# A change to a kernel

A Trainium2 kernel in raw Bass. Each change is traced through the code before it is run; then its result is given, and at the end why.

## The inputs

From the reference program:

~~~python
kernel_name = 'mk_adaln_attn_ffn_d1_seqx_r8_b8c92d'
~~~

The reference program's inputs, by name, type and shape:

~~~text
x: float32 [128, 32, 512]
cond_128: float32 [128, 128]
fside_S_0: float32 [32]
L0_cond_W0: float32 [128, 128]
L0_cond_b0: float32 [128]
L0_cond_W1: float32 [128, 128]
L0_cond_b1: float32 [128]
L0_cond_W2: float32 [128, 8]
L0_cond_b2: float32 [8]
L0_cond_weight: float32 [8, 32, 32, 1]
L0_cond_bias_k: float32 [8, 32]
L0_attn_in_proj_w: float32 [10304, 512]
L0_attn_conv_weight: float32 [6144, 4]
L0_attn_conv_bias: float32 [6144]
L0_attn_dt_bias: float32 [64]
L0_attn_A_log: float32 [64]
L0_attn_D: float32 [64]
L0_attn_norm_weight: float32 [4096]
L0_attn_out_proj_w: float32 [512, 4096]
L0_cond2_weight: float32 [32, 8, 9]
L0_cond2_c_weight: float32 [32, 128]
L0_ffn_qweight: int32 [8, 512, 16]
L0_ffn_lut4: float32 [512, 16]
L0_ffn_lut8: float32 [512, 256]
L0_ffn_bias: float32 [512]
~~~

## The kernel

This version passes the check below. Parts that the changes do not touch are left out, as marked.

~~~python
from contextlib import ExitStack
import concourse.bass as bass
from concourse import mybir
F32 = mybir.dt.float32
F32R = mybir.dt.float32r
I32 = mybir.dt.int32
U8 = mybir.dt.uint8
ALU = mybir.AluOpType
ACT = mybir.ActivationFunctionType
AX = mybir.AxisListType
ds = bass.ds
P = 128
NB, L, DM = 128, 32, 512
TOK = NB * L
BLK = 512
NBLK = TOK // BLK
TT = BLK // P
BT = P // L
KC = DM // P
H, HP, NS, G = 64, 64, 128, 8
INNER = H * HP
GN = G * NS
CONV = INNER + 2 * GN
HG = H // G
GI = INNER // G
CT = GI // P
# ... lines 27 to 31 left out
NIT = G * NBLK
# ... lines 33 to 35 left out
R = 4
NQ = (KW - 1 + R - 1) // R + 1
# ... lines 38 to 40 left out
NCBQ = KW * R
# ... lines 42 to 45 left out
NCV = 2 + CT
NPJ_ALL = NCV + CT
NWC = NCV + CT + KC
SEGB = TT * HG * L // 512
# ... lines 50 to 66 left out
class Places:
    def __init__(self, nc, at, end):
        self.nc, self.at, self.end = nc, at, end
    def take(self, name, shape, dt=F32):
        self.at = (self.at + 31) // 32 * 32
        t = self.nc.alloc_sbuf_tensor_at(name, shape, dt, offset=self.at)
# ... lines 73 to 79 left out
        self.at = (self.at + 31) // 32 * 32
# ... lines 81 to 88 left out
def weight_rows(a, n, g):
    if n >= NPJ_ALL:
        return a["L0_attn_out_proj_w"].rearrange("(m r) i -> r m i", r=R)[n - NPJ_ALL, :, ds(g * GI, GI)]
    first = ([2 * INNER + g * NS, 2 * INNER + GN + g * NS] + [INNER + g * GI + c * P for c in range(CT)]
             + [g * GI + c * P for c in range(CT)])
    return a["L0_attn_in_proj_w"][ds(first[n], P), :]
def mix_part(nc, a, sh, ctx):
    def sem(name):
        return ctx.enter_context(nc.semaphore(name))
    sb = Places(nc, sh.stage_at, sh.wot_at).take
# ... lines 99 to 124 left out
    ht = [Places(nc, sh.gy_at, sh.gy_at + HT_BYTES).take("ht_out", [P, 2, KC, BLK], F32R), sh.ht]
    over_segr = Places(nc, sh.segr_at, sh.segr_at + 4 * 2 * TT * HG * L)
    leaf = [over_segr.take(f"leaf4_{n}", [P, DM]) for n in range(3)]
    sp_e = over_segr.take("sp_e", [P, 2 * TT * H])
    raw = [nc.alloc_sbuf_tensor_at(f"raw{n}", [P, DM], F32, offset=TOP + 4 * DM * (2 * n + 1)) for n in range(NPJ_ALL)]
# ... lines 130 to 142 left out
    p_mlp, p_wdt = sh.bank[4:6]
    p_h = sh.bank[2:4] + sh.bank[0:2]
    p_agg = sh.bank[0:2]
    p_dt = sh.bank[6:8]
# ... lines 147 to 151 left out
    s_exp = sem("s1_experts_loaded")
# ... lines 153 to 185 left out
    sh.s_mixed = s_lo
    sh.s_turned = s_wps
# ... lines 188 to 193 left out
    def high_of(n):
        if n < NPJ_ALL:
            return sh.wt[:, n, 0, :, :].rearrange("p k c -> p (k c)"), sh.bank[TURN[n]][:, :]
        k = n - NPJ_ALL
        return sh.wot[:, 0, :, k * P:(k + 1) * P], sh.bank[TURN[n]][:, :].rearrange("p (c d) -> p c d", c=CT)
# ... lines 199 to 203 left out
    def copy_block(copy, c, lo, hi):
        rows = slice(c * L, (c + 1) * L)
# ... lines 206 to 209 left out
    def act_copy(act):
        return lambda dst, src: act.activation(dst, src, ACT.Copy)
    def by_position(plane):
        return plane.rearrange("p t (w s k) -> p t w k s", s=8, k=4)
    def sync_part(sp):
# ... lines 215 to 221 left out
        def load_x(j, u):
            sp.dma_start(xb[u][:, :, :], x_blk[ds(j, 1)].rearrange("o p t d -> p (o t) d")).then_inc(s_x[u], 16)
        for n in range(5):
            sp.dma_start(raw_chunk(n), weight_rows(a, n, 0)).then_inc(s_rawin[n], 16)
        for u in range(2):
            sp.sem_inc(s_hst[u], 16)
# ... lines 228 to 236 left out
        for s in range(R):
# ... lines 238 to 297 left out
    def tensor_part(pe):
        def turn(n):
# ... lines 300 to 305 left out
            for k in range(KC):
                ins = pe.transpose(sh.bank[TURN[n]][:, k * P:(k + 1) * P], raw_chunk(n)[:, k * P:(k + 1) * P], sh.ident[:, :])
# ... lines 308 to 335 left out
        pe.wait_ge(s_exp, 32)
# ... lines 337 to 446 left out
    def scalar_part(act):
        act.dma_start(cw[:, :], a["L0_cond2_c_weight"]).then_inc(s_cond, 16)
        act.dma_start(b2[:, :], a["L0_cond_b2"].partition_broadcast(NB)).then_inc(s_net[2], 16)
        act.dma_start(bias_k[:, :], a["L0_cond_bias_k"]).then_inc(s_exp, 16)
        act.dma_start(experts[:, :], a["L0_cond_weight"].rearrange("k o i u -> k (o i u)")).then_inc(s_exp, 16)
# ... lines 452 to 454 left out
        def weight_high(n):
            act.wait_ge(s_wps, n + 1)
            dst, src = high_of(n)
            act.activation(dst, src, ACT.Copy).then_inc(s_whi, 1)
# ... lines 459 to 478 left out
        act.activation(sh.mask_gtr[:, :], sh.mask_gt[:, :], ACT.Copy).then_inc(s_neg, 1)
# ... lines 480 to 496 left out
        def high(j, k):
# ... lines 498 to 500 left out
            act.activation(ht[j % 2][:, 0, k, :], p_h[k][:, :], ACT.Copy).then_inc(s_hi, 1)
        def low_plane(b):
            act.activation(sh.low_bits[:, b, :, :].rearrange("p t (w k s) -> p t w k s", s=8, k=4), by_position(bits[:, b, :, :]),
                           ACT.Copy).then_inc(s_plane, 1)
        for jj in range(NBLK // 2):
# ... lines 506 to 519 left out
            else:
                act.wait_ge(s_pe, 9)
                act.activation(wdt_t[:, 0, :, :].rearrange("p k h -> p (k h)"), p_wdt[:, 0:KC * H], ACT.Copy).then_inc(s_act, 1)
# ... lines 523 to 526 left out
                act.activation(sh.mask0[:, :, :].rearrange("p t (w k s) -> p t w k s", s=8, k=4), by_position(bits[:, 0, :, :]), ACT.Copy,
# ... lines 528 to 542 left out
            if jj == 2:
                act.wait_ge(s_bits, 4)
                act.activation(sh.hi[:, :, :].rearrange("p t (w k s) -> p t w k s", s=8, k=4), by_position(bits[:, 4, :, :]),
                               ACT.Copy).then_inc(s_plane, 1)
# ... lines 547 to 560 left out
    def vector_part(dve):
# ... lines 562 to 569 left out
        def make_lut_differences(lut):
            pair = lut[:, :, :].rearrange("p t (c u) -> p t c u", u=2).bitcast(I32)
            dve.tensor_tensor(pair[:, :, :, 1], pair[:, :, :, 1], pair[:, :, :, 0], ALU.bitwise_xor).then_inc(s_lutx, 1)
# ... lines 573 to 585 left out
        dve.sem_inc(s_lo, KC)
# ... lines 587 to 596 left out
        dve.tensor_scalar(att[:, :], att[:, :], erec[:, :], None, ALU.mult).then_inc(s_dve, 1)
# ... lines 598 to 629 left out
        dve.tensor_reduce(sh.mask_le[:, :], sh.mask_cb[:, :].rearrange("p (c l) -> p l c", l=L), axis=AX.X,
# ... lines 631 to 657 left out
        def decode(jj):
            def pair(n, dst, done=0):
                if NW4 * jj + done:
                    dve.wait_ge(s_w4, NW4 * jj + done)
                dve.tensor_scalar(dst.bitcast(I32), sh.mask0[:, jj, :], lut4[:, jj, 2 * n + 1:2 * n + 2].bitcast(I32),
                                  lut4[:, jj, 2 * n:2 * n + 1].bitcast(I32), ALU.bitwise_and, ALU.bitwise_xor).then_inc(s_w4, 1)
            def join(b, dst, src, done):
                if jj == 0:
                    dve.wait_ge(s_plane, b + 1)
                dve.wait_ge(s_w4, NW4 * jj + done)
                dve.copy_predicated(dst, sh.low_bits[:, b, jj, :], src).then_inc(s_w4, 1)
# ... lines 669 to 673 left out
            la, (lb, lc, ld) = w4[:, jj, :], [x[:, :] for x in leaf]
            pair(0, la)
            pair(1, lb)
# ... lines 677 to 680 left out
            pair(2, lc)
# ... lines 682 to 685 left out
            join(1, la, lb, 2)
            pair(3, ld)
            next_low(1)
            pair(4, lb, 4)
            join(1, lc, ld, 5)
            pair(5, ld, 7)
            next_low(2)
            join(2, la, lc, 7)
# ... lines 694 to 697 left out
            pair(6, lc, 9)
            join(1, lb, ld, 8)
            if jj < OT - 1:
                next_low(3)
            pair(7, ld, 11)
# ... lines 703 to 705 left out
            join(1, lc, ld, 12)
            if jj == 2:
                dve.wait_ge(s_neg, 3)
                dve.tensor_scalar(sh.neg_a[:, :], sh.neg_a[:, :], -1.0, None, ALU.mult).then_inc(s_neg, 1)
            join(2, lb, lc, 13)
            if jj < OT - 1:
                next_low(5)
            join(3, la, lb, 14)
# ... lines 714 to 725 left out
def attend_part(nc, a, sh, ctx):
    def sem(name):
        return ctx.enter_context(nc.semaphore(name))
    place = Places(nc, next_place(nc), RAW_AT)
    sb = place.take
    sh.stage_at = place.at
    stage = [sb(f"stage{n}", [P, DM]) for n in range(NSTAGE)]
    wt, ht, acc = sh.wt, sh.ht, sh.acc
    sh.wot_at = place.at
    wot = sb("wot", [P, 2, CT, DM], F32R)
    sh.wnext_at = place.at
    wnext = sb("wnext", [P, 2, 2, DM], F32R)
    cvw = sb("cvw", [P, NCV, TAPS])
    cvb = sb("cvb", [P, NCV])
    dsk = sb("dsk", [P, CT])
    nw = sb("nw", [P, CT])
    xc, z, y = sh.xc, sh.z, sh.y
    adt = sb("adt", [P, TT, HG])
    adts = sb("adts", [P, 2, TT * HG], F32R)
    rv = sb("rv", [P, TT])
    r = sb("r", [P, TT])
    here = sb("here", [P, DM], U8)
    warm = sb("warm", [P, 1])
    ssum = sb("ssum", [P, TT])
    gy_at = sh.gy_at = place.skip_to_line_of(sh.wot_at)
    gy = sb("gy", [P, CT, 2, BLK], F32R)
    sh.segr_at = place.skip_to_line_of(sh.mask_gtr_at)
# ... lines 753 to 763 stand in the diff
    bank = sh.bank
    XT, SEG, CB, OUT, SSQ, NEXT = (4, 5, 6, 7), (4, 5), 3, (5, 6, 7, 4), 3, (5, 6)
    scanned = sh.low_banks
    s_raw = [sem(f"s2_raw{u}") for u in range(2)]
    s_nps = sem("s2_nps")
    s_nhi = sem("s2_nhi")
    s_nlo = sem("s2_nlo")
    s_nst = sem("s2_nst")
    s_wt = [sem(f"s2_wt{n}") for n in range(NCV + CT)]
    s_wot = sem("s2_wot")
    sh.s_wt, sh.s_wot = s_wt, s_wot
    s_cvp = sem("s2_conv_params")
    s_dnp = sem("s2_d_norm_params")
    s_ht = sem("s2_ht")
    s_accin = sem("s2_accin")
    s_xin = [sem(f"s2_xin{t}") for t in range(TT)]
    s_xsort = sem("s2_x_sorted")
    s_accst = sh.s_accst
    s_proj = sem("s2_proj")
    s_tap = sem("s2_tap")
    s_cvstep = sem("s2_cvstep")
    s_conv = sem("s2_conv")
    s_silu = sem("s2_silu")
    s_z = sem("s2_z")
    s_adt = sem("s2_adt")
    s_segr = sem("s2_segr")
    s_seg = sem("s2_seg")
    s_exp = sem("s2_exp")
    s_xt = sem("s2_xt")
# ... lines 793 to 799 stand in the diff
    s_uhi = sem("s2_uhi")
    s_ulo = sem("s2_ulo")
    s_sq = sem("s2_sq")
    s_sqsum = sem("s2_sqsum")
    s_sqturn = sem("s2_squares_turned")
    s_ssq = sem("s2_ssq")
    s_rv = sem("s2_rv")
    s_r = sem("s2_r")
    s_out = sem("s2_out")
    s_acc = sem("s2_acc")
    s_w8 = sem("s2_w8")
    s_w8go = sem("s2_w8_operands_ready")
    NCP, NDP = 6, 3
    NPJ = NCV + CT
    cw = a["L0_attn_conv_weight"]
    cb = a["L0_attn_conv_bias"].rearrange("(c o) -> c o", o=1)
    d_v = a["L0_attn_D"].rearrange("(g c u) -> u g c", g=G, u=2)
    nw_v = a["L0_attn_norm_weight"].rearrange("(g c p) -> g p c", g=G, p=P)
    def load_conv_params(g, queue):
        for lo, n, c0 in ((0, 1, INNER + g * NS), (1, 1, INNER + GN + g * NS), (2, CT, g * GI)):
            queue.dma_start(cvw[:, lo:lo + n, :], cw[ds(c0, n * P), :].rearrange("(c p) k -> p c k", p=P)).then_inc(s_cvp, 16)
            queue.dma_start(cvb[:, lo:lo + n], cb[ds(c0, n * P), :].rearrange("(c p) o -> p (c o)", p=P)).then_inc(s_cvp, 16)
    def first_params(sp):
        sp.sem_inc(s_accst, 16)
        sp.sem_inc(s_ht, 16)
        load_conv_params(0, sp)
        load_d_norm(0, sp)
    sh.first_params = first_params
    def load_d_norm(g, queue):
        for u in range(2):
            queue.dma_start(dsk[u * HP:(u + 1) * HP, :], d_v[u, ds(g, 1), :].to_broadcast([HP, CT])).then_inc(s_dnp, 16)
        queue.dma_start(nw[:, :], nw_v[ds(g, 1)].rearrange("o p c -> p (o c)")).then_inc(s_dnp, 16)
    def sync_part(sp):
# ... lines 833 to 841 left out
        def step(g, j, last, first=False):
# ... lines 843 to 853 left out
            if turn:
                for n in range(NPJ - 1):
                    sp.wait_ge(s_proj, NPJ * it + n + 1)
                    sp.dma_start(wt[:, n, :, :, :].rearrange("p a k n -> p (a k n)").bitcast(F32),
                                 sh.wt_d[ds(g, 1), n].rearrange("o p n -> p (o n)")).then_inc(s_wt[n], 16)
                    if n == NCV:
                        sp.wait_ge(s_conv, NCV * (it + 1))
                        load_conv_params(nxt, sp)
            if over:
                sp.wait_ge(s_proj, NPJ * it + 7)
                sp.dma_start(sh.w4_nat[:, :, :].rearrange("p t i -> p (t i)"), sh.w4_d).then_inc(sh.s_w, 16)
                x2p_v = sh.acc_d.rearrange("(j b i) (s m) -> j s i b m", b=BLK // L, i=L, s=R)
                for h in range(2):
                    bs = slice(h * BLK // L // 2, (h + 1) * BLK // L // 2)
                    for s in range(R):
                        sp.dma_start(sh.x2p0[s * L:(s + 1) * L, bs, 1:1 + P], x2p_v[0, s, :, bs, :]).then_inc(sh.s_x2p[0][h], 16)
                sp.dma_start(sh.x2_0[:, :, :, :].rearrange("p t r m -> p t (r m)"), acc_v[0]).then_inc(sh.s_x2[0], 16)
            if not last:
                sp.wait_ge(s_nlo, 2 * it + 2)
                for u, n in enumerate(next_chunks(j)):
                    sp.dma_start(sh.wt_d[ds(g, 1), n].rearrange("o p n -> p (o n)"),
# ... lines 875 to 880 left out
                    sp.wait_ge(s_ulo, CT * it + t + 1)
                    sp.dma_start(z[:, t, :], x_v[j, :, t, :]).then_inc(s_xin[t], 16)
            if over:
                sp.dma_start(sh.ctx_all[:, :], sh.ctxb_d.rearrange("b o -> (b o)").partition_broadcast(P)).then_inc(sh.s_par, 16)
                sp.dma_start(sh.bias[:, :], a["L0_ffn_bias"].partition_broadcast(P)).then_inc(sh.s_par, 16)
            if turn:
                n = NPJ - 1
                sp.wait_ge(s_nst, 32 * it + 64)
                sp.dma_start(wt[:, n, :, :, :].rearrange("p a k n -> p (a k n)").bitcast(F32),
                             sh.wt_d[ds(g, 1), n].rearrange("o p n -> p (o n)")).then_inc(s_wt[n], 16)
                sp.wait_ge(s_u, CT * (it + 1))
                load_d_norm(nxt, sp)
                sp.wait_ge(s_out, TT * (it + 1))
                for k in range(KC):
                    sp.dma_start(wot[:, :, :, k * P:(k + 1) * P].rearrange("p a c n -> p (a c) n").bitcast(F32),
                                 sh.wt_d[ds(g, 1), NPJ + k].rearrange("o p (a n) -> p (o a) n", n=P)).then_inc(s_wot, 16)
            sp.wait_ge(s_acc, TT * it + 2 * TT)
            sp.dma_start(acc_v[j], acc[:, :, :]).then_inc(s_accst, 16)
        sp.sem_inc(s_nst, 32)
        sp.wait_ge(sh.s_turned, NWC)
        for j in range(NBLK):
            step(0, j, False, first=True)
        with sp.Fori(1, G - 1) as g:
            for j in range(NBLK):
                step(g, j, False)
        for j in range(NBLK):
# ... lines 907 to 922 stand in the diff
        v = sh.gmask[:, :].rearrange("p (q o) -> p q o", o=CG)
        for n, (base, step, cm) in enumerate(((0, -CG, 1), (CG - 1, CG, -1))):
            pool.wait_ge(sh.s_mask, n + 2)
            pool.affine_select(out=v, in_=v, compare_op=ALU.is_ge, fill=0.0, base=base,
# ... lines 927 to 937 stand in the diff
                for r_out in range(R):
                    k = R * q + s - r_out
                    if 0 <= k < KW:
                        pool.tensor_tensor(sh.cbq[rows, q, r_out, :].rearrange("p (g o) -> p g o", o=CG),
                                           sh.cbn[rows, :, k].unsqueeze(1).to_broadcast([L, L // CG, CG]), same,
# ... lines 943 to 953 stand in the diff
        root(NIT - 1)
    def tensor_part(pe):
        def attend(g, j, prepare):
            it = NBLK * g + j
            def project(n):
                pe.wait_ge(s_wt[n], 16 * g + 16)
                pb = bank[PROJ_BANK[n]]
                for q, (l, rr) in enumerate(PASSES):
                    for k in range(KC):
                        ins = pe.matmul(pb[:, :], wt[:, n, l, k, :], ht[:, rr, k, :],
                                        start=(q == 0 and k == 0), stop=(q == 2 and k == KC - 1))
                ins.then_inc(s_proj, 1)
            def turn_x(t):
                for c in range(CT):
                    ins = pe.transpose(bank[XT[t]][:, c * P:(c + 1) * P], xc[:, 2 + c, t * P:(t + 1) * P], sh.ident[:, :])
                ins.then_inc(s_xt, 1)
            def scan(c):
                for t in range(TT):
                    for u in range(2):
                        h = 2 * c + u
                        for b in range(BT):
                            rows = slice(b * L, (b + 1) * L)
                            ins = pe.matmul(scanned[u * HP:(u + 1) * HP, b, (c * TT + t) * L:(c * TT + t + 1) * L],
                                            dtx[rows, t, h * HP:(h + 1) * HP], m[rows, t, h, :], start=True, stop=True)
                return ins
            pe.wait_ge(s_ht, 16 * it + 16)
            for n in range(NCV):
                if n == 0:
                    pe.wait_ge(s_y, CT * it + CT)
                elif n >= 3:
                    pe.wait_ge(s_conv, NCV * it + n - 2)
                project(n)
            pe.wait_ge(s_wot, 16 * KC * g + 16 * KC)
            pe.wait_ge(s_silu, NCV * it + 2)
            pe.wait_ge(s_rv, it + 1)
            for t in range(TT):
                for b in range(BT):
                    cols = slice(t * P + b * L, t * P + (b + 1) * L)
                    ins = pe.matmul(bank[CB][b * L:(b + 1) * L, t * L:(t + 1) * L], xc[:, 0, cols], xc[:, 1, cols],
                                    start=True, stop=True)
            ins.then_inc(s_cb, 1)
            pe.wait_ge(s_segr, 2 * it + 4)
            pe.wait_ge(s_acc, TT * it + TT)
            for q in range(SEGB):
                for half in range(2):
                    ins = pe.matmul(bank[SEG[q]][:, :], sh.mask_gtr[:, :],
                                    segr[:, half, q * 2 * HG:(q + 1) * 2 * HG, :].rearrange("p h l -> p (h l)"),
                                    start=(half == 0), stop=(half == 1))
                ins.then_inc(s_seg, 1)
            for c in range(CT - 2):
                pe.wait_ge(s_conv, NCV * it + 4 + c)
                project(NCV + c)
            pe.wait_ge(s_silu, NCV * it + NCV)
            pe.wait_ge(s_exp, SEGB * it + SEGB)
            for t in range(TT):
                turn_x(t)
            pe.wait_ge(s_conv, NCV * it + NCV)
            project(NCV + CT - 2)
            for u in range(2 if prepare else 0):
                pe.wait_ge(s_raw[u], 16 * it + 16)
                pe.wait_ge(s_dtx, TT * it + 2 + u)
# ... lines 1015 to 1021 stand in the diff
                ins = scan(c)
            ins.then_inc(s_yp, 1)
            project(NCV + CT - 1)
            if prepare:
                pe.wait_ge(s_nlo, 2 * it + 2)
            for c in range(CT):
                if c == CT - 1:
                    pe.wait_ge(s_y, CT * it + 2 * CT)
                    pe.wait_ge(s_sqsum, (CT - 1) * (it + 1))
                    for t in range(TT):
                        ins = pe.transpose(bank[SSQ][:, t * P:(t + 1) * P], y[:, 0, t * P:(t + 1) * P], sh.ident[:, :])
                    ins.then_inc(s_sqturn, 1)
                pe.wait_ge(s_ulo, CT * it + c + 1)
                for t in range(TT):
                    if c == 0 and OUT[t] == PROJ_BANK[NCV + CT - 1]:
                        pe.wait_ge(s_z, CT * it + 2 * CT)
                    for q, (l, rr) in enumerate(PASSES):
                        ins = pe.matmul(bank[OUT[t]][:, :], gy[:, c, l, t * P:(t + 1) * P], wot[:, rr, c, :],
                                        start=(c == 0 and q == 0), stop=(c == CT - 1 and q == 2))
                    if c == CT - 1:
                        ins.then_inc(s_out, 1)
        with pe.Fori(0, G - 1) as g:
            with pe.Fori(0, NBLK) as j:
                attend(g, j, True)
        with pe.Fori(0, NBLK) as j:
            attend(G - 1, j, False)
        pe.wait_ge(s_y, CT * NIT + CT)
        pe.wait_ge(sh.s_cbq, NCBQ)
        pe.wait_ge(sh.s_halo, 2)
        pe.wait_ge(sh.s_x2p[0][0], 16 * R)
        for t in range(2):
            conv2(pe, bank[t], sh.x2p0, sh.cbq, t).then_inc(sh.s_cv, 1)
    def scalar_part(act):
        def attend(g, j, prepare, first=False):
            it = NBLK * g + j
            def silu(n):
                act.wait_ge(s_conv, NCV * it + n + 1)
                act.activation(xc[:, n, :], xc[:, n, :], ACT.Silu).then_inc(s_silu, 1)
            def gate(c):
                act.wait_ge(s_proj, NPJ * it + NCV + c + 1)
                act.activation(z[:, c, :], bank[PROJ_BANK[NCV + c]][:, :], ACT.Silu).then_inc(s_z, 1)
            def skip(c):
                act.activation(xc[:, 2 + c, :], xc[:, 2 + c, :], ACT.Copy, scale=dsk[:, c:c + 1]).then_inc(s_skip, 1)
            def high(c):
                act.wait_ge(s_u, CT * it + c + 1)
                act.activation(gy[:, c, 0, :], z[:, c, :], ACT.Copy).then_inc(s_uhi, 1)
                act.activation(y[:, c, :], y[:, c, :], ACT.Square).then_inc(s_sq, 1)
            act.activation(warm[:, :], sh.ones[:, 0:1], ACT.Silu)
            for n in range(NCV):
                act.wait_ge(s_proj, NPJ * it + n + 1)
                if n == 0:
                    act.wait_ge(s_cvp, 16 * NCP * g + 16 * NCP)
                act.activation(xc[:, n, :], bank[PROJ_BANK[n]][:, :], ACT.Identity, bias=cvb[:, n:n + 1],
                               scale=cvw[:, n, TAPS - 1:TAPS]).then_inc(s_tap, 1)
                if 0 < n < NCV - 1:
                    silu(n - 1)
            for q in range(SEGB):
                act.wait_ge(s_seg, SEGB * it + SEGB + q + 1)
                act.activation(decay[:, 2 * q:2 * q + 2, :, :].rearrange("p t h l -> p (t h l)"),
                               bank[SEG[q]][:, :], ACT.Exp).then_inc(s_exp, 1)
            silu(NCV - 2)
# ... lines 1083 to 1090 stand in the diff
            for u in range(2 if prepare else 0):
                act.wait_ge(s_nps, 2 * it + u + 1)
                act.wait_ge(s_nst, 32 * it + 32)
                act.activation(wnext[:, u, 0, :], bank[NEXT[u]][:, :], ACT.Copy).then_inc(s_nhi, 1)
            skip(2)
            skip(3)
            high(0)
            high(1)
            gate(3)
            high(2)
            high(3)
            act.wait_ge(s_sqturn, it + 1)
            act.wait_ge(s_rv, it + 1)
            for t in range(TT):
                ins = act.activation(bank[SSQ][:, t * P:(t + 1) * P], bank[SSQ][:, t * P:(t + 1) * P], ACT.Copy, accum_out=ssum[:, t:t + 1])
            ins.then_inc(s_ssq, 1)
            if first:
                act.wait_ge(s_accst, 16 * it + 16)
                for t in range(TT):
                    act.wait_ge(s_xin[t], 16 * it + 16)
                    act.activation(acc[:, t, :].rearrange("p (r m) -> p r m", r=R), z[:, t, :].rearrange("p (m r) -> p r m", r=R),
                                   ACT.Copy).then_inc(s_xsort, 1)
        with act.Fori(0, NBLK) as j:
            attend(0, j, True, first=True)
        with act.Fori(1, G - 1) as g:
            with act.Fori(0, NBLK) as j:
                attend(g, j, True)
        with act.Fori(0, NBLK) as j:
            attend(G - 1, j, False)
    def vector_part(dve):
        lut8 = sh.lut8[:, :, :].rearrange("p t c -> p (t c)").bitcast(I32)
        la, lb, lc, ld = (x[:, :] for x in leaf)
        def attend(wt_tile, gl, j, prepare, first=False):
            g = G // OT * wt_tile + gl
            it = NBLK * g + j
            def w8_step(done):
                dve.wait_ge(s_w8, NW8 * it + done + 1)
            def pair(n, dst, done):
                w8_step(done)
                dve.tensor_scalar(dst.bitcast(I32), sh.mask0[:, wt_tile, :], lut8[:, ds(NLOW * it + 2 * n + 1, 1)],
                                  lut8[:, ds(NLOW * it + 2 * n, 1)], ALU.bitwise_and, ALU.bitwise_xor).then_inc(s_w8, 1)
            def join(b, dst, src, done=None):
                if done is not None:
                    w8_step(done)
                    dve.sem_inc(s_w8go, 1)
                dve.copy_predicated(dst, sh.low_bits[:, b, wt_tile, :], src).then_inc(s_w8, 1)
            def find_here(done):
                w8_step(done)
                dve.tensor_scalar(here[:, :], sh.hi[:, wt_tile, :], sh.code_no[:, ds(NBLK * gl + j, 1)], None,
                                  ALU.is_equal).then_inc(s_w8, 1)
            dve.wait_ge(s_segr, 2 * it + 2)
            dve.tensor_tensor(adt[:, :, :], sh.dt[:, ds(TT * j, TT), ds(HG * g, HG)],
                              sh.neg_a[:, ds(HG * g, HG)].unsqueeze(1).to_broadcast([P, TT, HG]), ALU.mult).then_inc(s_adt, 1)
            dve.wait_ge(s_adt, 4 * it + 1)
            dve.tensor_scalar(adt[:, :, :], adt[:, :, :], DECAY_FLOOR, None, ALU.max).then_inc(s_adt, 1)
            dve.wait_ge(s_adt, 4 * it + 2)
            adt_v = adt[:, :, :].rearrange("p t h -> p (t h)")
# ... lines 1148 to 1160 stand in the diff
                    dst = xc[:, n, :].rearrange("p (b l) -> p b l", l=L)[:, :, k:L]
                    ins = dve.scalar_tensor_tensor(dst, src, cvw[:, n, TAPS - 1 - k:TAPS - k], dst, ALU.mult, ALU.add)
                    if k < TAPS - 1:
                        ins.then_inc(s_cvstep, 1)
                        dve.wait_ge(s_cvstep, (TAPS - 2) * (NCV * it + n) + k)
                ins.then_inc(s_conv, 1)
                if n == 2:
                    pair(0, la, 0)
                elif n == 3:
                    pair(1, lb, 0)
                elif n == 4:
                    pair(2, lc, 0)
                elif n == 5:
                    pair(3, ld, 0)
# ... lines 1175 to 1200 stand in the diff
                                  ALU.subtract).then_inc(s_nlo, 1)
            def low(c):
                dve.wait_ge(s_uhi, CT * it + c + 1)
                dve.tensor_tensor(gy[:, c, 1, :], z[:, c, :], gy[:, c, 0, :].bitcast(F32), ALU.subtract).then_inc(s_ulo, 1)
            def by_residue(plane):
                return plane.rearrange("p (t b l) -> p b t l", t=TT, l=L)
            for c in range(CT):
                if c == 0:
                    dve.wait_ge(s_yp, it + 1)
                    dve.wait_ge(s_dnp, 16 * NDP * g + 16 * NDP)
                dve.wait_ge(s_skip, CT * it + c + 1)
                dve.tensor_tensor(by_residue(y[:, c, :]), by_residue(xc[:, 2 + c, :]),
                                  scanned[:, :, c * P:(c + 1) * P].rearrange("p b (t l) -> p b t l", l=L),
                                  ALU.add).then_inc(s_y, 1)
                dve.wait_ge(s_z, CT * it + CT + c + 1)
                dve.wait_ge(s_y, CT * it + CT + c + 1)
                dve.scalar_tensor_tensor(z[:, c, :], z[:, c, :], nw[:, c:c + 1], y[:, c, :], ALU.mult, ALU.mult).then_inc(s_u, 1)
                if c > 0:
                    low(c - 1)
            def add_squares(c):
                dve.wait_ge(s_sq, CT * it + c + 1)
                if c > 1:
                    dve.wait_ge(s_sqsum, (CT - 1) * it + c - 1)
# ... lines 1224 to 1242 stand in the diff
            for t in range(TT):
                dve.wait_ge(s_out, TT * it + t + 1)
                if first:
                    dve.wait_ge(s_xsort, TT * it + t + 1)
                dve.scalar_tensor_tensor(acc[:, t, :], bank[OUT[t]][:, :], r[:, t:t + 1], acc[:, t, :],
                                         ALU.mult, ALU.add).then_inc(s_acc, 1)
        with dve.Fori(0, NBLK) as j:
            attend(0, 0, j, True, first=True)
        with dve.Fori(0, NBLK) as j:
            attend(0, 1, j, True)
        for wt_tile in range(1, OT):
            with dve.Fori(0, G // OT - (wt_tile == OT - 1)) as gl:
                with dve.Fori(0, NBLK) as j:
                    attend(wt_tile, gl, j, True)
        with dve.Fori(0, NBLK) as j:
            attend(OT - 1, G // OT - 1, j, False)
    def open_gpsimd(pool):
        pool.sem_inc(s_segr, 2)
    def open_tensor(pe):
        pe.sem_inc(s_seg, SEGB)
    def open_scalar(act):
        act.sem_inc(s_z, CT)
    def open_vector(dve):
# ... lines 1266 to 1271 stand in the diff
def mix_and_attend(nc, a, sh):
    with ExitStack() as ctx:
        sh.bank = [sh.low_banks[:, n, :] for n in range(BT)] + [ctx.enter_context(nc.psum_tensor(f"bank{n}", [P, 512], F32)) for n in range(BT, 8)]
        opens, attends = attend_part(nc, a, sh, ctx)
        open_gpsimd, open_tensor, open_scalar, open_vector = opens
        attend_sync, attend_gpsimd, attend_tensor, attend_scalar, attend_vector = attends
        mix_sync, mix_gpsimd, mix_tensor, mix_scalar, mix_vector = mix_part(nc, a, sh, ctx)
        with nc.Block() as block:
            @block.sync
            def _(sp):
                mix_sync(sp)
                attend_sync(sp)
            @block.gpsimd
            def _(pool):
                open_gpsimd(pool)
                mix_gpsimd(pool)
                attend_gpsimd(pool)
            @block.tensor
            def _(pe):
                open_tensor(pe)
                mix_tensor(pe)
                attend_tensor(pe)
            @block.scalar
            def _(act):
                open_scalar(act)
                mix_scalar(act)
# ... lines 1298 to 1309 left out
def stage3(nc, a, sh, out):
    with ExitStack() as ctx:
        def sb(name, shape, dt=F32):
            return ctx.enter_context(nc.sbuf_tensor(name, shape, dt))
        def sem(name):
            return ctx.enter_context(nc.semaphore(name))
        w4, ctxb, bias, cbq = sh.w4_nat, sh.ctx_all, sh.bias, sh.cbq
        wq_at = next_place(nc)
        wq = sb("wq", [P, 2, 2, R, DM], F32R)
        x2 = [sh.x2_0, sb("x2_1", [P, TT, R, P])]
        x2p = [sh.x2p0, sb("x2p1", [P, BLK // L, MW])]
        xb = sb("x2b", [P, TT, DM])
        x3 = [sb(f"x3_{u}", [P, R, P]) for u in range(2)]
        sq = [sb(f"sq{u}", [P, R, P]) for u in range(2)]
# ... lines 1324 to 1327 left out
        x3t = sb("x3t", [P, 2, TT, R, P], F32R)
# ... lines 1329 to 1359 left out
        with nc.Block() as block:
            x2_v = sh.acc_d.rearrange("(j t p) d -> j p t d", t=TT, p=P)
            x2p_v = sh.acc_d.rearrange("(j b i) (s m) -> j s i b m", b=BLK // L, i=L, s=R)
            out_v = out.rearrange("b i d -> (b i) d").rearrange("(j t p) d -> j t p d", t=TT, p=P)
            @block.sync
            def _(sp):
                def load_rows(jj, u):
                    sp.dma_start(x2[u][:, :, :, :].rearrange("p t r m -> p t (r m)"),
                                 x2_v[ds(2 * jj + u, 1)].rearrange("o p t d -> p (o t) d")).then_inc(s_x2[u], 16)
                def load_phases(jj, u, halves=(0, 1)):
                    for h in halves:
                        bs = slice(h * BLK // L // 2, (h + 1) * BLK // L // 2)
                        for s in range(R):
                            sp.dma_start(x2p[u][s * L:(s + 1) * L, bs, 1:1 + P],
                                         x2p_v[ds(2 * jj + u, 1), s, :, bs, :].rearrange("o i b m -> i (o b) m")).then_inc(s_x2p[u][h], 16)
                def store(jj, u, t):
                    sp.wait_ge(s_fin, no(jj, u, t) + 1 + TT)
                    sp.dma_start(out_v[ds(2 * jj + u, 1), t].rearrange("o p d -> p (o d)"), res[u][:, t, :]).then_inc(s_out[u], 16)
                for u in range(2):
                    sp.sem_inc(s_out[u], 16 * TT)
                load_phases(0, 1)
                load_rows(0, 1)
                sp.wait_ge(sh.s_accst, 16 * NIT + 16)
                with sp.Fori(0, NJJ - 1) as jj:
# ... lines 1384 to 1397 left out
            def _(pool):
# ... lines 1399 to 1404 left out
                def with_bias(jj, u, t):
# ... lines 1406 to 1408 left out
                    pool.tensor_tensor(xb[:, t, :].rearrange("p (m r) -> p m r", r=R), x2[u][:, t, :, :].rearrange("p r m -> p m r"),
                                       bias[:, :].rearrange("p (m r) -> p m r", r=R), ALU.add).then_inc(s_xb, 1)
# ... lines 1411 to 1413 left out
                with pool.Fori(0, NJJ - 1) as jj:
# ... lines 1415 to 1422 left out
            def _(pe):
                pe.sem_inc(s_y, TT)
                n = 0
                pe.wait_ge(s_w, 16)
                for w in (w4, sh.w8):
                    for r in range(R):
                        if READ_OUT[n]:
                            pe.wait_ge(s_wlo, READ_OUT[n])
                        for t in range(OT):
                            ins = pe.transpose(p_tr[n][:, t * P:(t + 1) * P], w[:, t, :].rearrange("p (m r) -> p r m", r=R)[:, r, :],
# ... lines 1433 to 1435 left out
                def conv(jj, u, t):
                    if t % 2 == 0:
                        pe.wait_ge(s_x2p[u][t // 2], 16 * R * jj + 16 * R)
# ... lines 1439 to 1444 left out
                def ffn(jj, u, t):
                    pe.wait_ge(s_x3lo, no(jj, u, t) + 3)
                    pe.wait_ge(s_fin, no(jj, u, t) + 3)
                    for q in range(2):
                        pe.wait_ge(s_wlo, R * q + R)
                        for n, (l, rr) in enumerate(PASSES):
                            for r in range(R):
                                ins = pe.matmul(p_y[t % 2][q][:, :], x3t[:, l, t, r, :], wq[:, q, rr, r, :],
                                                start=(n == 0 and r == 0), stop=(n == 2 and r == R - 1))
                        ins.then_inc(s_ycold if q == 0 else s_y, 1)
                pe.wait_ge(s_halo, 4)
                with pe.Fori(0, NJJ - 1) as jj:
# ... lines 1457 to 1466 left out
            def _(act):
                def weights_high(q):
                    for r in range(R):
                        act.wait_ge(s_wps, R * q + r + 1)
                        act.activation(wq[:, q, 0, r, :], p_tr[R * q + r][:, :], ACT.Copy).then_inc(s_whi, 1)
                def tile(j, t):
                    act.wait_ge(s_x3, TT * j + t + 3)
                    act.wait_ge(s_y, TT * j + t + 1)
                    act.activation(x3t[:, 0, t, :, :], x3[t % 2][:, :, :], ACT.Copy).then_inc(s_x3hi, 1)
# ... lines 1476 to 1480 left out
                with act.Fori(0, NBLK - 1) as j:
# ... lines 1482 to 1487 left out
            def _(dve):
                dve.sem_inc(s_x3, 2)
                dve.sem_inc(s_x3lo, 2)
                dve.sem_inc(s_sqs, 2)
                dve.sem_inc(s_hot, 4)
                dve.sem_inc(s_fin, TT)
                def weights_low(q):
                    for r in range(R):
                        dve.wait_ge(s_whi, R * q + r + 1)
                        dve.tensor_tensor(wq[:, q, 1, r, :], p_tr[R * q + r][:, :], wq[:, q, 0, r, :].bitcast(F32), ALU.subtract).then_inc(s_wlo, 1)
                dve.wait_ge(s_par, 32)
                def context(jj, u, t):
                    dve.wait_ge(s_cv, no(jj, u, t) + 1)
                    dve.wait_ge(s_x3lo, no(jj, u, t) + 1)
                    dve.tensor_tensor(x3[t % 2][:, :, :].rearrange("p r (b o) -> p r b o", o=L),
                                      p_cv[t % 2][:, :].rearrange("p (b r o) -> p r b o", r=R, o=L),
                                      ctxb[:, ds(no(jj, u, t) * P, P)].rearrange("p (b o) -> p b o", o=L).unsqueeze(1).to_broadcast([P, R, BT, L]),
# ... lines 1505 to 1514 left out
                def finish(jj, u, t):
# ... lines 1516 to 1520 left out
                    dve.scalar_tensor_tensor(res[u][:, t, :], p_y[t % 2][0][:, :], cold[:, t:t + 1], xb[:, t, :],
                                             ALU.mult, ALU.add).then_inc(s_half, 1)
                    dve.wait_ge(s_half, no(jj, u, t) + 1)
                    dve.wait_ge(s_y, no(jj, u, t) + 1 + TT)
                    dve.scalar_tensor_tensor(res[u][:, t, :], p_y[t % 2][1][:, :], hot[:, t:t + 1], res[u][:, t, :],
                                             ALU.mult, ALU.add).then_inc(s_fin, 1)
# ... lines 1527 to 1532 left out
                with dve.Fori(0, NJJ - 1) as jj:
# ... lines 1534 to 1544 left out
def build(nc, a, out):
    sh = Shared()
    with ExitStack() as ctx:
        def sb(name, shape, dt=F32):
            return ctx.enter_context(nc.sbuf_tensor(name, shape, dt))
        ctx.enter_context(nc.allow_non_contiguous_dma(reason="parameters laid out by channel, a few KB"))
        sh.ident = sb("ident", [P, P])
        sh.ones = sb("ones", [P, P])
        sh.w8 = sb("w8", [P, OT, DM])
        sh.cbn = sb("cbn", [P, CG, KW])
        sh.cbq = sb("cbq", [P, NQ, R, L])
        sh.gmask = sb("gmask", [P, P])
        def sem(name):
            return ctx.enter_context(nc.semaphore(name))
        sh.s_accst = sem("residual_stored")
        sh.s_cbn = sem("conv2_weights_loaded")
        sh.s_mask = sem("conv2_mask")
        sh.s_cbq = sem("conv2_weights_spread")
        sh.s_halo = sem("halo_zeroed")
        sh.s_w = sem("w4_loaded")
        sh.s_par = sem("ctx_bias_loaded")
        sh.s_x2 = [sem(f"rows_loaded{u}") for u in range(2)]
        sh.s_x2p = [[sem(f"phases_loaded{u}{h}") for h in range(2)] for u in range(2)]
        sh.s_cv = sem("conv2_done")
        sh.low_banks = ctx.enter_context(nc.psum_tensor("low_banks", [P, BT, 512], F32))
        sh.p_cv = [sh.low_banks[:, u, :] for u in range(2)]
        def at_top(name, shape, offset, dt=F32):
            return nc.alloc_sbuf_tensor_at(name, shape, dt, offset=TOP + offset)
        sh.mix = nc.alloc_sbuf_tensor_at("mix", [P, NBLK * TT, P], F32, offset=RAW_AT)
        sh.xb = [nc.alloc_sbuf_tensor_at(f"xb{u}", [P, TT, DM], F32, offset=RAW_AT + 4 * TOK + 4 * TT * DM * u) for u in range(2)]
        sh.xc = nc.alloc_sbuf_tensor_at("xc", [P, NCV, BLK], F32, offset=RAW_AT)
        sh.z = nc.alloc_sbuf_tensor_at("z", [P, CT, BLK], F32, offset=RAW_AT + 4 * NCV * BLK)
        sh.y = nc.alloc_sbuf_tensor_at("y", [P, CT, BLK], F32, offset=RAW_AT + 4 * (NCV + CT) * BLK)
        sh.leaf8 = [nc.alloc_sbuf_tensor_at(f"leaf8_{n}", [P, DM], F32, offset=RAW_AT + 4 * (NCV + 2 * CT) * BLK + 4 * DM * n) for n in range(2)]
        sh.wt = at_top("wt", [P, NCV + CT, 2, KC, P], 0, F32R)
        sh.ht = at_top("ht", [P, 2, KC, BLK], WT_BYTES, F32R)
        sh.acc = at_top("acc", [P, TT, DM], WT_BYTES + HT_BYTES)
        sh.w4_nat = at_top("w4_nat", [P, OT, DM], W4_AT)
        sh.x2p0 = at_top("x2p0", [P, BLK // L, MW], X2P_AT)
        sh.x2_0 = at_top("x2_0", [P, TT, R, P], X2_AT)
        sh.ctx_all = at_top("ctx_all", [P, TOK], CTX_AT)
        sh.bias = at_top("bias", [P, DM], BIAS_AT)
        attn = ctx.enter_context(ExitStack())
        def sb2(name, shape, dt=F32):
            return attn.enter_context(nc.sbuf_tensor(name, shape, dt))
        sh.mask_cb = sb2("mask_cb", [P, P])
        sh.mask_gt = sb2("mask_gt", [P, P])
        sh.mask_gtr_at = next_place(nc)
        sh.mask_gtr = sb2("mask_gtr", [P, P], F32R)
        sh.mask_le = sb2("mask_le", [P, L])
        sh.neg_half = sb2("neg_half", [P, TT])
        sh.code_no = sb2("code_no", [P, NLOW])
        sh.dt = sb2("dt_all", [P, TOK // P, H])
        sh.neg_a = sb2("neg_a", [P, H])
        sh.mask0 = sb2("mask0", [P, OT, DM], I32)
        sh.low_bits = sb2("low_bits", [P, 4, OT, DM], U8)
        sh.hi = sb2("hi_code", [P, OT, DM], U8)
        sh.lut8 = sb2("lut8", [P, OT, NCODE])
        sh.h_d = nc.dram_tensor("h_d", (NBLK, P, 2 * KC * BLK), F32).ap()
        sh.acc_d = nc.dram_tensor("acc_d", (TOK, DM), F32).ap()
        sh.aggb_d = nc.dram_tensor("aggb_d", (2, NB, L), F32).ap()
        sh.ctxb_d = nc.dram_tensor("ctxb_d", (NB, L), F32).ap()
        sh.wt_d = nc.dram_tensor("wt_d", (G, NWC, P, 2 * KC * P), F32).ap()
        sh.w4_d = nc.dram_tensor("w4_d", (P, OT * DM), F32).ap()
# ... lines 1609 to 1629 left out
~~~

## The check

Each version is built for the chip and then run in the instruction-level simulator with its race detector on. The run must end, and the outputs must be finite and agree with the reference within bounds. A version can fail by a data race, a semaphore race, a deadlock, NaN or inf, wrong values, a read of memory that it has not written, or a refusal by the build. The simulator fills memory that was never written with NaN and refuses most reads of bytes that still belong to an earlier tile.

## Change 1, to the kernel above

~~~diff
--- before.py
+++ after.py
@@ -753,11 +753,11 @@
     segr = sb("segr", [P, 2, TT * HG, L], F32R)
     decay = y[:, CT // 2:, :].rearrange("p c n -> p (c n)").rearrange("p (t h l) -> p t h l", t=TT, h=HG)
     sh.cbm_at = place.at
-    cbm = sb("cbm", [P, TT, L])
-    sb("qw_room", [P, TT, P - L])
+    sb("qw_room", [P, TT, P])
     sh.dtx_at = place.at
     dtx = sb("dtx", [P, TT, GI])
     m = nc.alloc_sbuf_tensor_at("m", [P, TT, HG, L], F32, offset=gy_at)
+    step_of = nc.alloc_sbuf_tensor_at("step_of", [P, TT, HG, L], F32, offset=gy_at + 4 * TT * HG * L)
     leaf = stage[2:] + sh.leaf8
     sh.stage, sh.wot = stage, wot
     sh.acc_at = TOP + WT_BYTES + HT_BYTES
@@ -793,7 +793,10 @@
     s_dtx = sem("s2_dtx")
     s_skip = sem("s2_x_times_d")
     s_cb = sem("s2_cb")
-    s_cbm = sem("s2_cbm")
+    s_stepgo = sem("s2_step_place_free")
+    s_step = sem("s2_dt_spread")
+    s_stepped = sem("s2_decay_times_dt")
+    s_m = sem("s2_scan_matrix")
     s_yp = sem("s2_yp")
     s_y = sem("s2_y")
     s_u = sem("s2_u")
@@ -907,16 +910,28 @@
             step(G - 1, j, True)
         sp.wait_ge(s_nst, 32 * NBLK * (G - 1) + 32)
     def gpsimd_part(pool):
-        def scan_products(it):
+        def scan_products(g, j):
+            it = NBLK * g + j
             for half in range(2):
                 pool.wait_ge(s_adt, 4 * it + 3 + half)
                 pool.wait_ge(s_seg, SEGB * it + SEGB)
                 pool.tensor_tensor(segr[:, half, :, :], adts[:, half, :].bitcast(F32).unsqueeze(2).to_broadcast([P, TT * HG, L]),
                                    sh.mask_le[:, :].unsqueeze(1).to_broadcast([P, TT * HG, L]), ALU.mult).then_inc(s_segr, 1)
+            pool.wait_ge(s_m, SEGB * it + SEGB)
+            pool.sem_inc(s_stepgo, 1)
+            pool.tensor_tensor(step_of[:, :, :, :], sh.dt[:, ds(TT * j, TT), ds(HG * g, HG)].unsqueeze(3).to_broadcast([P, TT, HG, L]),
+                               sh.mask_le[:, :].unsqueeze(1).unsqueeze(1).to_broadcast([P, TT, HG, L]), ALU.mult).then_inc(s_step, 1)
+        def decay_products(g, j):
+            it = NBLK * g + j
+            pool.wait_ge(s_step, it + 1)
+            for q in range(SEGB):
+                tiles = slice(q * TT // SEGB, (q + 1) * TT // SEGB)
+                pool.wait_ge(s_exp, SEGB * it + q + 1)
+                pool.tensor_tensor(decay[:, tiles, :, :], decay[:, tiles, :, :], step_of[:, tiles, :, :], ALU.mult).then_inc(s_stepped, 1)
         def root(it):
             pool.wait_ge(s_rv, it + 2)
             pool.tensor_tensor(r[:, :], rv[:, :], sh.neg_half[:, 0:TT], ALU.pow).then_inc(s_r, 1)
-        scan_products(0)
+        scan_products(0, 0)
         pool.wait_ge(s_segr, 4)
         pool.memset(sh.cbq[:, :, :, :], 0.0).then_inc(sh.s_mask, 1)
         pool.memset(sh.gmask[:, :], 1.0).then_inc(sh.s_mask, 1)
@@ -927,11 +942,13 @@
                                pattern=[[step, P // CG], [0, CG]], channel_multiplier=cm).then_inc(sh.s_mask, 1)
         pool.wait_ge(sh.s_cbn, 16 * R * (L // CG))
         pool.wait_ge(sh.s_mask, 4)
+        decay_products(0, 0)
         root(0)
         spread = 0
         for s in range(R):
-            scan_products(1 + s)
+            scan_products(0, 1 + s)
             pool.wait_ge(s_segr, 2 * s + 6)
+            pool.wait_ge(s_step, s + 2)
             rows = slice(s * L, (s + 1) * L)
             same = sh.gmask[rows, rows].rearrange("p (g o) -> p g o", o=CG)
             for q in range(NQ):
@@ -943,11 +960,21 @@
                                            ALU.mult).then_inc(sh.s_cbq, 1)
                         spread += 1
             pool.wait_ge(sh.s_cbq, spread)
+            decay_products(0, 1 + s)
             root(1 + s)
-        with pool.Fori(1 + R, NIT - 1) as it:
-            scan_products(it)
-            root(it)
-        scan_products(NIT - 1)
+        def scan_pass(g, j):
+            scan_products(g, j)
+            decay_products(g, j)
+            root(NBLK * g + j)
+        with pool.Fori(1 + R, NBLK) as j:
+            scan_pass(0, j)
+        with pool.Fori(1, G - 1) as g:
+            with pool.Fori(0, NBLK) as j:
+                scan_pass(g, j)
+        with pool.Fori(0, NBLK - 1) as j:
+            scan_pass(G - 1, j)
+        scan_products(G - 1, NBLK - 1)
+        decay_products(G - 1, NBLK - 1)
         pool.wait_ge(s_proj, NPJ * (NIT - 1) + 7)
         pool.memset(sh.x2p0[:, :, 0:1], 0.0).then_inc(sh.s_halo, 1)
         pool.memset(sh.x2p0[:, :, 1 + P:], 0.0).then_inc(sh.s_halo, 1)
@@ -1015,7 +1042,7 @@
                 for k in range(KC):
                     ins = pe.transpose(bank[NEXT[u]][:, k * P:(k + 1) * P], stage[u][:, k * P:(k + 1) * P], sh.ident[:, :])
                 ins.then_inc(s_nps, 1)
-            pe.wait_ge(s_cbm, it + 1)
+            pe.wait_ge(s_m, SEGB * it + 2 * SEGB)
             pe.wait_ge(s_dtx, TT * it + TT)
             pe.wait_ge(s_z, CT * it + CT + 3)
             for c in range(CT):
@@ -1083,8 +1110,10 @@
             silu(NCV - 1)
             gate(0)
             gate(1)
+            for t in range(TT):
+                act.wait_ge(s_xt, TT * it + t + 1)
+                act.activation(dtx[:, t, :], bank[XT[t]][:, :], ACT.Copy).then_inc(s_dtx, 1)
             act.wait_ge(s_dnp, 16 * NDP * g + 16 * NDP)
-            act.wait_ge(s_xt, TT * it + TT)
             skip(0)
             skip(1)
             gate(2)
@@ -1148,13 +1177,7 @@
             dve.tensor_copy(adts[:, 0, :], adt_v).then_inc(s_adt, 1)
             dve.wait_ge(s_adt, 4 * it + 3)
             dve.tensor_tensor(adts[:, 1, :], adt_v, adts[:, 0, :].bitcast(F32), ALU.subtract).then_inc(s_adt, 1)
-            def spread_cb():
-                dve.wait_ge(s_cb, it + 1)
-                dve.tensor_tensor(cbm[:, :, :], bank[CB][:, 0:TT * L].rearrange("p (t l) -> p t l", t=TT),
-                                  sh.mask_le[:, :].unsqueeze(1).to_broadcast([P, TT, L]), ALU.mult).then_inc(s_cbm, 1)
             for n in range(NCV):
-                if n == NCV - 1:
-                    spread_cb()
                 dve.wait_ge(s_tap, NCV * it + n + 1)
                 for k in range(1, TAPS):
                     src = bank[PROJ_BANK[n]][:, :].rearrange("p (b l) -> p b l", l=L)[:, :, 0:L - k]
@@ -1175,26 +1198,28 @@
                     find_here(0)
             def scan_matrix(q):
                 tiles = slice(q * TT // SEGB, (q + 1) * TT // SEGB)
-                dve.wait_ge(s_exp, SEGB * it + q + 1)
-                dve.tensor_tensor(m[:, tiles, :, :], cbm[:, tiles, :].unsqueeze(2).to_broadcast([P, TT // SEGB, HG, L]),
-                                  decay[:, tiles, :, :], ALU.mult)
-            def times_dt(t):
-                dve.wait_ge(s_xt, TT * it + t + 1)
-                dve.tensor_tensor(dtx[:, t, :].rearrange("p (h c) -> p h c", h=HG),
-                                  bank[XT[t]][:, :].rearrange("p (h c) -> p h c", h=HG),
-                                  sh.dt[:, ds(TT * j + t, 1), ds(HG * g, HG)].rearrange("p o h -> p (o h)").unsqueeze(2).to_broadcast([P, HG, HP]),
-                                  ALU.mult).then_inc(s_dtx, 1)
-            dve.wait_ge(s_cbm, it + 1)
+                if q == 0:
+                    dve.wait_ge(s_cb, it + 1)
+                dve.wait_ge(s_stepped, SEGB * it + q + 1)
+                products = bank[CB][:, 0:TT * L].rearrange("p (t l) -> p t l", t=TT)
+                dve.tensor_tensor(m[:, tiles, :, :], products[:, tiles, :].unsqueeze(2).to_broadcast([P, TT // SEGB, HG, L]),
+                                  decay[:, tiles, :, :], ALU.mult).then_inc(s_m, 1)
             for q in range(SEGB):
                 scan_matrix(q)
             join(1, la, lb, 5)
             join(1, lc, ld)
-            for t in range(TT):
-                times_dt(t)
             pair(4, lb, 6)
             pair(5, ld, 7)
             join(2, la, lc)
             join(1, lb, ld, 9)
+            pair(6, lc, 10)
+            pair(7, ld, 11)
+            join(1, lc, ld, 13)
+            join(2, lb, lc, 14)
+            join(3, la, lb, 15)
+            w8_step(16)
+            dve.sem_inc(s_w8go, 1)
+            dve.copy_predicated(sh.w8[:, wt_tile, :], here[:, :], la).then_inc(s_w8, 1)
             for u in range(2 if prepare else 0):
                 dve.wait_ge(s_nhi, 2 * it + u + 1)
                 dve.tensor_tensor(wnext[:, u, 1, :], bank[NEXT[u]][:, :], wnext[:, u, 0, :].bitcast(F32),
@@ -1224,19 +1249,10 @@
                 dve.tensor_tensor(y[:, 0, :], y[:, 0, :], y[:, c, :], ALU.add).then_inc(s_sqsum, 1)
             add_squares(1)
             low(CT - 1)
-            pair(6, lc, 10)
             add_squares(2)
-            pair(7, ld, 11)
             add_squares(3)
             dve.wait_ge(s_ssq, it + 1)
-            w8_step(13)
             dve.tensor_scalar(rv[:, :], ssum[:, :], 1.0 / GI, EPS, ALU.mult, ALU.add).then_inc(s_rv, 1)
-            join(1, lc, ld)
-            join(2, lb, lc, 14)
-            join(3, la, lb, 15)
-            w8_step(16)
-            dve.sem_inc(s_w8go, 1)
-            dve.copy_predicated(sh.w8[:, wt_tile, :], here[:, :], la).then_inc(s_w8, 1)
             dve.wait_ge(s_r, it + 1)
             if not first:
                 dve.wait_ge(s_accin, 16 * (it - NBLK) + 16)
@@ -1266,6 +1282,7 @@
         dve.sem_inc(s_y, CT)
         dve.sem_inc(s_acc, TT)
         dve.sem_inc(s_rv, 1)
+        dve.sem_inc(s_m, SEGB)
         dve.sem_inc(s_w8, 1)
     return ((open_gpsimd, open_tensor, open_scalar, open_vector),
             (sync_part, gpsimd_part, tensor_part, scalar_part, vector_part))
~~~

### Trace

**Step 1. The hunks.**
- H1: `cbm` goes and `qw_room` grows to `[P, TT, P]`. New `step_of` `[P, TT, HG, L]` sits at `gy_at + 4*TT*HG*L`, inside `gy`.
- H2: `s_cbm` goes; `s_stepgo`, `s_step`, `s_stepped`, `s_m` arrive.
- H3: `scan_products(g, j)` also writes `step_of`. New `decay_products` multiplies `decay` in place on GpSimd.
- H4, H5: calls to `decay_products`, a wait on `s_step`, and the pool loop split by `g` and `j`.
- H6: the PE waits on `s_m` in place of `s_cbm`.
- H7: ScalarE copies `bank[XT[t]]` to `dtx` and increments `s_dtx`.
- H8: `spread_cb` is removed.
- H9: `scan_matrix` reads `bank[CB]` directly and increments `s_m`. `times_dt` is removed and the `w8` tail moves up.
- H10: the old `w8` tail and `w8_step(13)` go.
- H11: `s_m` opens at `SEGB`.

**Step 2. Constants and bytes.** TT=4, HG=8, L=32, CT=4, NCV=6, NBLK=8, NIT=64, SEGB=2. `gy` is 4·2·512·4 = 16384 bytes per partition. `gy[:, 0, 0]` holds bytes 0–2047, `gy[:, 0, 1]` 2048–4095, `gy[:, 1, 0]` 4096–6143 and `gy[:, 1, 1]` 6144–8191. `m` covers 0–4095, which is `gy[:, 0]`. `step_of` covers 4096–8191, which is `gy[:, 1]`. The old `cbm` plus `qw_room` was 512 + 1536 bytes and the new `qw_room` is 2048, so no later address moves. The pool operands `step_of`, `sh.dt`, `mask_le` and `decay` are all in SBUF, as GpSimd requires.

**Step 3. Is `step_of` written while the previous trip still uses `gy[:, 1]`?** In trip it−1, `high(1)` writes `gy[:, 1, 0]`, `low(1)` writes `gy[:, 1, 1]`, and the PE reads both in the `bank[OUT[t]]` matmuls. The pool's waits ahead of the write are these:
- `s_adt >= 4*it+4`: the DVE's `adts` instruction of trip it has completed. Earlier in its stream the DVE passed `dve.wait_ge(s_out, TT*(it-1)+t+1)` for t=0..3. For it=1 that is `s_out >= 4`, raised by the last matmul at c=3, t=3. The Trainium skill, "PSUM — Partial Sum Buffer", states that matmuls complete in program order, so the c=1 reads of `gy` have finished.
- `s_seg >= 2*it+2`: the SEG matmuls of trip it−1.
- `s_m >= 2*it+2`: opened at 2 and raised by 2 per trip, so this is `scan_matrix` of trip it−1. It gives 2 at it=0, 4 at it=1 and 128 at it=63.

The chain `s_out` → `s_adt` orders the write for it ≥ 1.

**Step 4. Trip 0 of the same write.** The mix part places `ht[0]` ("ht_out", `[P, 2, KC, BLK]`, 16384 bytes) at `sh.gy_at`, so `step_of` overlaps its bytes 4096–8191, which are `ht[0][:, 0, 2:4, :]`. ScalarE writes them for even j in `high(j, k)`, and `sh.h_d` is the DRAM tensor with that block shape. At it=0 the pool waits for `s_adt >= 4`, `s_seg >= 2` (met by `open_tensor`) and `s_m >= 2` (met by `open_vector`). Its only live ordering is therefore the end of `mix_vector` through `s_adt`. That covers the DVE's own work on `ht[0]` and whatever the DVE waited for. `s_hst[u]`, opened by `sp.sem_inc(s_hst[u], 16)`, has the form of a store-done count for each `ht` buffer, and no added line waits on it. Does anything else order the last store out of `ht[0]` (j=6) before the pool's write? `m` at it=0 is written after `s_cb` and `s_exp`, which follow `pe.wait_ge(s_ht, 16*it+16)` and several projections. `step_of` is written without waiting for any of those. The store and its waits lie in left-out lines of `mix_part`, so the printed lines neither show that race nor close it.

**Step 5. Later readers and overwriters of `step_of`.** `decay_products` waits on `s_step >= it+1` (1, 2, … 64) before it reads. The next writer of those bytes is `high(1)`, after `s_u >= 4*it+2`. That follows `s_yp`, then the PE scan, then `s_m >= 2*it+4`, then `s_stepped >= 2*it+2`, so the pool's reads are finished. The pool's write in trip it+1 waits on `s_m >= 2*it+4`, which likewise follows both `s_stepped` increments.

**Step 6. `decay`.** ScalarE writes half q and raises `s_exp`. The pool waits on `s_exp >= 2*it+q+1` and multiplies in place. The DVE waits on `s_stepped >= 2*it+q+1`. `decay` aliases `y[:, 2:]`, which the DVE next writes after `s_yp`, and that follows `s_m`. The Exp of trip it+1 waits on `s_seg`, which follows `pe.wait_ge(s_rv, it+2)`, after the square sums. Each hand-over has its wait.

**Step 7. Bank 3 (CB and SSQ).** The DVE now reads bank 3 later, in `scan_matrix`. The SSQ transposes come after the scan, so after `s_m >= 2*it+4`. `PROJ_BANK` is left out, so the question is whether a projection lands on bank 3 in between. `project(6)` and `project(7)` wait on `s_conv >= 6*it+4` and `+5`, which frees the banks of n=3 and n=4. In the old code `spread_cb` stood after conv 4, so neither projection was ordered after it, and neither can be in bank 3. `project(8)` waits on `s_conv >= 6*it+6`, the bank of n=5. `project(5)` has no wait between it and the CB matmuls that frees its bank, so that bank is not 3 if the reuse reading holds. If it does not hold, `project(8)` would race with `scan_matrix`. `project(8)` writes that bank after `turn_x` with no `s_dtx` wait, while banks 4–7 may still hold XT, so the candidates are 0–3, and the wait points to n=5's bank. `project(9)` follows the scan.

**Step 8. `dtx` on ScalarE.** It waits on `s_xt >= 4*it+t+1`. At t=3 this equals the removed wait for `s_xt >= 4*it+4`, so `skip` still follows all transposes. The old readers of `dtx` are the scan of trip it−1, ahead of `turn_x` on the PE. The NEXT transposes wait on `s_dtx >= 4*it+2+u`, which frees banks 5 and 6. `gate(0)` and `gate(1)` need only projections issued before `turn_x`, so no cycle forms.

**Step 9. Values.** Rows of `m` and `dtx` are the contraction index. `dt[row, t, h]` and `mask_le` move from `dtx` and `cbm` into `decay`, and the product is unchanged. `TT*j` and `HG*g` match the old indices.

**Step 10. `s_w8` counts.** Five operations plus the opening 1 bring the count to 6. The joins give 7 and 8, pairs 4 and 5 give 9 and 10, and the joins give 11 and 12. `pair(6, lc, 10)` waits for 11, the join that read `lc`. `pair(7, ld, 11)` waits for 12. These give 13 and 14. `join(1, lc, ld, 13)` waits for 14, and the rest wait for 15, 16 and 17. `rv` keeps `s_ssq`, and its last reader is covered by `s_r`.

**Step 11. Pool order and deadlock.** The trips run 0, 1–4, 5–7, 8–55, 56–62, 63. `root(it-1)` precedes `scan_products(g, j)` of trip it. `s_exp` needs only `s_segr`, which is raised earlier. At it=63 `s_proj >= 9th-wait 7 + NPJ*63` is reached before the PE needs `s_m`. All waits are reachable. Pool and DVE counters advance at most one trip ahead, since each wait chain returns through the other engine.

**Step 12. Weighing.** No printed line gives a certain fault. The steady-state hazards close through `s_adt`, `s_m` and `s_stepped`. The riskiest new access is the write of `step_of` over `gy[:, 1]`, which `pool.wait_ge(s_adt, 4 * it + 3 + half)` closes for it ≥ 1. At it=0 the write lands on `ht_out` with only the end of the DVE's mix work ahead of it, and no added line waits on that buffer's store. That early write has no printed closing wait, so a data race at trip 0 is the likeliest first failure. A pass is the close second.

Verdict before the run: it fails with a data race (chance of passing: 45 in 100).

### Result

The version passed the check. It also gave the right result on a Trainium2 chip.

## Why change 1 passed

A near version failed with a data race:

~~~text
RaceCondition: Serialization hazard (Pool instruction with Q7 core 2 reading SBUF partitions 32-47 then Pool instruction with Q7 core 0 reading SBUF partitions 32-47): the earlier instruction is Pool instruction #57 and engine Pool is only synchronized with Pool instructions through #56 when the current instruction issues; two Q7 cores both reading, or both writing, the same 16 SBUF partitions at the same time can corrupt data and hang the Pool engine (seen on trn2 hardware). Make the Pool engine wait for the earlier instruction's completion before it issues the current one.
Earlier instruction:
[cut]
~~~

From that version to this one:

~~~diff
--- before.py
+++ after.py
@@ -949,4 +949,5 @@
             scan_products(0, 1 + s)
             pool.wait_ge(s_segr, 2 * s + 6)
+            pool.wait_ge(s_step, s + 2)
             rows = slice(s * L, (s + 1) * L)
             same = sh.gmask[rows, rows].rearrange("p (g o) -> p g o", o=CG)
~~~

The weak place is the GpSimd loop that spreads `sh.cbq`. `scan_products(0, 1 + s)` now ends with the `step_of` write, which reads `sh.dt` and `sh.mask_le` on all 128 partitions. The products that follow read `sh.cbn` and `sh.gmask` on `rows` alone, partitions 32–63 at s=1.

The rule comes from the message: two Q7 cores must not read the same 16 partitions at once, so the Pool engine must wait for the earlier instruction. The instruction texts are cut. #57 (core 2, partitions 32–47) is likely the `step_of` write of trip 2, #56 the second `segr` write, and the core 0 reader the first `cbq` product at s=1.

In the original kernel the last instruction before the products was the `segr` write, covered by `pool.wait_ge(s_segr, 2 * s + 6)`, 8 at s=1. That wait now stops one instruction short. `pool.wait_ge(s_step, s + 2)` closes the gap: 3 at s=1, the count after trips 0, 1 and 2. On the way out, `pool.wait_ge(sh.s_cbq, spread)` precedes `decay_products`.

The near version on a chip: not run.

The trace in hindsight. Step 4 conceded that "the printed lines neither show that race nor close it", yet step 12 called it "the likeliest first failure". The race detector reported no such race; the closing order is not printed. Step 4 assumed that the last store from `ht[0]` is j=6 and that `pe.wait_ge(s_ht, 16*it+16)` shields `m`. At it=0 that wait is met by `sp.sem_inc(s_ht, 16)` in `first_params`, so `m` overlays `ht_out` with no printed store wait either. Step 4's "only live ordering" was also wrong: the Pool block runs `mix_gpsimd(pool)` before `attend_gpsimd(pool)`, so the Pool engine's own mix work and waits, which are left out, also come before the `step_of` write. With every printed hazard closed, the forecast should have been a pass.

Step 1 listed "a wait on `s_step`", but no step visited `pool.wait_ge(s_step, s + 2)` or asked what the `step_of` write's GpSimd neighbours read. `rows = slice(s * L, (s + 1) * L)` shows the partition range changing there.

Step 11's "`s_proj >= 9th-wait 7 + NPJ*63`" is garbled: NPJ is 10, so the value is 637. Its "`s_exp` needs only `s_segr`" is also false: the SEG matmuls stand behind `pe.wait_ge(s_acc, TT * it + TT)` too, which for it ≥ 1 needs `root(it-1)`; that root comes earlier in the Pool stream, so no deadlock follows.

To carry over. When a GpSimd instruction is added just before GpSimd instructions that cover a different partition range, check that the wait between them counts the new last instruction, even where the two share no tensor. A suspected race whose deciding lines are left out should not outrank printed hazards that all close.
